# A change to a kernel

A Trainium2 kernel in raw Bass for eight cores. Each change is traced through the code before it is run; then its result is given, and at the end why.

## The inputs

From the reference program:

~~~python
kernel_name = 'mk_sandwich_d1_jaxref_2048_765626'
def setup_inputs(seed: int = 0):
    np.random.seed(seed)
    _w = jnp.asarray
    def _L0_attn_setup():
        import jax, jax.numpy as jnp
        import numpy as np
        D_MODEL = 2048
        N_HEADS = 16
        HEAD_DIM = D_MODEL // N_HEADS
        B, T = (2, 2048)
        key = jax.random.key(seed)
        ks = jax.random.split(key, 9)
        s = 0.02
        x = jax.random.normal(ks[0], (B, T, D_MODEL), dtype=jnp.float32)
        Wq = jax.random.normal(ks[1], (N_HEADS, D_MODEL, HEAD_DIM), dtype=jnp.float32) * s
        bq = jax.random.normal(ks[2], (N_HEADS, HEAD_DIM), dtype=jnp.float32) * s
        Wk = jax.random.normal(ks[3], (N_HEADS, D_MODEL, HEAD_DIM), dtype=jnp.float32) * s
        bk = jax.random.normal(ks[4], (N_HEADS, HEAD_DIM), dtype=jnp.float32) * s
        Wv = jax.random.normal(ks[5], (N_HEADS, D_MODEL, HEAD_DIM), dtype=jnp.float32) * s
        bv = jax.random.normal(ks[6], (N_HEADS, HEAD_DIM), dtype=jnp.float32) * s
        Wo = jax.random.normal(ks[7], (D_MODEL, D_MODEL), dtype=jnp.float32) * s
        bo = jax.random.normal(ks[8], (D_MODEL,), dtype=jnp.float32) * s
        return {'x': x, 'Wq': Wq, 'bq': bq, 'Wk': Wk, 'bk': bk, 'Wv': Wv, 'bv': bv, 'Wo': Wo, 'bo': bo}
    _L0_attn_in = _L0_attn_setup()
    def _L0_ffn_setup():
        import jax, jax.numpy as jnp
        import numpy as np
        EPS = 1e-07
        def per_token_quant_int8(x, eps=EPS):
            absmax = jnp.max(jnp.abs(x), axis=-1, keepdims=True)
            scale = jnp.maximum(absmax, eps) / 127.0
            q = jnp.clip(jnp.round(x / scale), -128, 127).astype(jnp.int8)
            return (q, scale)
        key = jax.random.key(seed)
        k1, k2, k3, k4 = jax.random.split(key, 4)
        B, S, IN, OUT = (4, 4096, 2048, 2048)
        x = jax.random.normal(k1, (B, S, IN), dtype=jnp.float32)
        weight = jax.random.randint(k2, (OUT, IN), -127, 128, dtype=jnp.int32).astype(jnp.int8)
        w_scale = jax.random.uniform(k3, (OUT, 1), dtype=jnp.float32) * 0.01 + 0.0001
        bias = jax.random.normal(k4, (OUT,), dtype=jnp.float32)
        return {'x': x, 'weight': weight, 'w_scale': w_scale, 'bias': bias}
    _L0_ffn_in = _L0_ffn_setup()
    _d = {
        "L0_attn_x": _L0_attn_in["x"],
        "L0_attn_Wq": _L0_attn_in["Wq"],
        "L0_attn_bq": _L0_attn_in["bq"],
        "L0_attn_Wk": _L0_attn_in["Wk"],
        "L0_attn_bk": _L0_attn_in["bk"],
        "L0_attn_Wv": _L0_attn_in["Wv"],
        "L0_attn_bv": _L0_attn_in["bv"],
        "L0_attn_Wo": _L0_attn_in["Wo"],
        "L0_attn_bo": _L0_attn_in["bo"],
        "L0_ffn_weight": _L0_ffn_in["weight"],
        "L0_ffn_w_scale": _L0_ffn_in["w_scale"],
        "L0_ffn_bias": _L0_ffn_in["bias"],
    }
    _x0 = _d["L0_attn_x"]
    _d["L0_attn_x"] = jax.random.normal(jax.random.fold_in(jax.random.key(seed), 1), (4, 4096, 2048), dtype=_x0.dtype)
    del _x0
    return _d
~~~

## The kernel

This version passes the check below. Parts that the changes do not touch are left out, as marked.

~~~python
import contextlib
import numpy as np
import ml_dtypes
import concourse.bass as bass
import concourse.mybir as mybir
from concourse.bass_utils import run_bass_kernel_spmd
F32 = mybir.dt.float32
BF16 = mybir.dt.bfloat16
I8 = mybir.dt.int8
ALU = mybir.AluOpType
AF = mybir.ActivationFunctionType
AX = mybir.AxisListType
LN_EPS = 1e-5
Q_EPS = 1e-7
ROUND = 12582912.0
T, C, H, D = 4096, 2048, 16, 128
NT = T // 128
KC = C // 128
NG = 4
SCALE = float(D) ** -0.5
# ... lines 21 to 30 stand in the diff
        self.q0 = queries[0][0]
        self.NQ = sum(n for _, n in queries)
        self.NJ = len(jobs)
        self.job_of = {job: j for j, job in enumerate(jobs)}
        self.last_k = max(j for j, (kind, _) in enumerate(jobs) if kind == "k")
        self.keys = []
        for a, n in queries:
            seen = [(s, 0, False) for s in range(self.NK) if tiles[s] < tiles[a]]
            self.keys.append(seen + [(a + i, i, True) for i in range(n)])
        self.steps = [(c, v) + k for c, ks in enumerate(self.keys) for v, k in enumerate(ks)]
        self.N = len(self.steps)
        self.first = [0]
        for ks in self.keys:
            self.first.append(self.first[-1] + len(ks))
        self.groups = [1 if ks[1][1] else 4 for ks in self.keys]
        self.masks = [0]
        for k in self.steps:
            self.masks.append(self.masks[-1] + k[4])
        self.batch, self.begin, self.ends = [], [], []
        for ks in self.keys:
            size = -(-len(ks) // -(-len(ks) // SB))
            for v in range(len(ks)):
# ... lines 53 to 56 left out
        self.o_fill = [min(136, max(0, 70 * (i - o_from) // (self.N - o_from)
                                    + max(0, 7 * (i - self.N)))) for i in range(self.N + END + 1)]
        assert self.o_fill[-1] == 136
        self.o_done = [min(i for i in range(self.N + END) if self.o_fill[i + 1] >= 17 * jj + 17)
                       for jj in range(8)]
        self.bounds = {}
        for j, (kind, c) in enumerate(jobs):
            if kind == "q":
                self.bounds[j] = ("q", c)
        for r, ks in enumerate(rounds):
            self.bounds[max(self.job_of[("k", c)] for c in ks)] = ("k", r)
        self.round_at = {c: (r, i) for r, ks in enumerate(rounds) for i, c in enumerate(ks)}
        cost = [1 + 2 * (queries if kind == "q" else chunks)[c][1]
                for kind, c in jobs for _ in range(KC)]
        room = [8 + queries[c][1] - q0 for c, _, _, q0, _ in self.steps[:-2]]
# ... lines 72 to 77 left out
        self.done = [min(i for i in range(self.N) if self.filler[i + 1] >= 16 * j + 16)
                     for j in range(self.NJ)]
        self.late = [2 if len(ks) <= 6 else 0 for ks in self.keys]
        self.split_at, self.comb_at = splits, combs
        for c in range(self.NC):
            assert splits[c] > self.first[c + 1] - 1 + LAG + self.late[c]
            assert combs[c] > splits[c] > (combs[c - 1] if c else combs[-1] - self.N)
        taken = {(x + d) % self.N for x in self.comb_at for d in (-2, -1, 0, 1, 2, 3)}
        near = {(x + 4) % self.N for x in self.comb_at}
        self.bound_at = {}
        for j in sorted(self.bounds):
            at = self.done[j] + 3
            limit = min(d for i, (kind, _) in enumerate(jobs) if kind == jobs[j][0]
                        for d in (self.done[i], self.done[i] + self.N) if d > self.done[j])
            while at % self.N in taken or (at % self.N in near and at + 1 < limit):
                at += 1
            taken |= {at % self.N, (at + 1) % self.N}
            self.bound_at[at] = j
        order = []
        for t in range(self.NK):
            order.append(("v", 0, t))
            if t >= V2_AT:
                order.append(("v", 1, t))
        order += [("v", 1, t) for t in range(V2_AT)]
        order += [("kq", 0, j) for j in range(self.NJ)]
        order += [("v", g, t) for g in (2, 3) for t in range(self.NK)]
        order += [("kq", h, j) for h in range(1, H) for j in range(self.NJ)]
        self.job_no = {job: n for n, job in enumerate(order)}
        self.v_jobs = [job for job in order if job[0] == "v"]
        self.v_no = {job[1:]: n for n, job in enumerate(self.v_jobs)}
        self.v_end = [1 + max(self.job_no[("v", g, t)] for t in range(self.NK))
                      for g in range(NG)]
        self.kq_end = [1 + self.job_no[("kq", h, self.NJ - 1)] for h in range(H)]
        uses = [("bound", 0, j) for j in sorted(self.bounds)]
        for g in range(H * self.N + LAG + 8):
            if self.comb_due(g):
                uses.append(("comb",) + self.comb_due(g))
# ... lines 115 to 122 stand in the diff
            if 1 <= h < H and i in self.bound_at:
                return h, self.bound_at[i]
        return None
    def comb_due(self, g):
        if g >= H * self.N:
            return (H - 1, self.NC - 1) if g == H * self.N + LAG + 3 else None
        for h in (g // self.N, g // self.N - 1):
            i = g - h * self.N
            if 0 <= h < H and i in self.comb_at:
                return h, self.comb_at.index(i)
        return None
    def split_due(self, g):
        for h in (g // self.N, g // self.N - 1):
            i = g - h * self.N
            if 0 <= h < H and i in self.split_at:
                return h, self.split_at.index(i)
        return None
    def sums_due(self, g):
        for late in (2, 0):
            u = g - LAG - late
            if 0 <= u < H * self.N and self.ends[u % self.N] and \
                    self.late[self.steps[u % self.N][0]] == late:
                return u
        return None
    def copy_due(self, g):
        for h in (g // self.N, g // self.N - 1):
            i = g - h * self.N
            if self.copies and 0 <= h < H and i in self.copies:
                return h, self.copies.index(i)
        return None
    def bounded_before(self, h, j):
        kind = self.jobs[j][0]
        before = [(g, i) for g in (h - 1, h) for i in self.bounds
                  if g >= 0 and self.bounds[i][0] == kind and (g, i) < (h, j)]
        return max(before) if before else None
    def xt(self, t, kc):
        a, n = next((a, n) for a, n in self.chunks if a <= t < a + n)
        return a * 128 * KC + kc * n * 128 + (t - a) * 128
    def frees(self, lo, hi):
        of = [j for j, (kind, c) in enumerate(self.jobs)
              for a, n in [(self.queries if kind == "q" else self.chunks)[c]]
              for x, m in self.chunks if x <= a < x + m
              if x * 128 * KC < hi and (x + m) * 128 * KC > lo]
        return max(of) if of else None
EVEN = [(0, 3), (3, 3), (6, 3), (9, 4), (13, 4), (17, 4)]
PLANS = [
    Plan(list(range(21)), EVEN, EVEN,
# ... lines 170 to 183 stand in the diff
NCM = max(p.NC for p in PLANS)
KQ = max(p.NK + p.NQ for p in PLANS) * 128
SEMS = (["id_in", "const_in", "cst", "rw_ok", "wqk0", "wqk1"]
        + ["wv%d%d" % (s, k) for s in range(2) for k in range(4)] + ["bv%d" % g for g in range(NG)]
        + ["x_in%d" % i for i in range(4)] + ["ws%d" % i for i in range(4)] + ["wc"]
        + ["bn_a", "sd_a", "rs_a", "nm_a", "ln_a", "tp_mm", "tp_ev"]
        + ["job_mm", "job_ev"] + ["vs%d" % i for i in range(4)] + ["vl0", "vl1"]
        + ["sq_ok", "misc_mm", "misc_rd", "kr_ok", "km_ok", "bt_ok", "pw_ok", "negb_ok"]
        + ["s_mm", "exp_ok", "mask_ok", "pv_mm", "den_mm", "hi_ok", "lo_ok", "rec_ok", "yc_ok", "y_ev"]
        + ["ys%d" % i for i in range(4)]
        + ["wo%d" % i for i in range(4)] + ["w8%d" % i for i in range(4)]
        + ["cw_in", "cf_in", "bo_in", "bo_a", "bo_ok", "yj0", "yj1", "xc0", "xc1", "xc2", "xc3"]
        + ["o_mm", "bn_o", "bn_c", "bn_l", "ag_a", "ag_c", "sd_c", "rs_c", "nm_c",
           "ln2", "x1_ok", "ln3", "am_ok", "sc_ok", "rc_ok", "qt_ok", "qn_ok", "qx0", "qx1",
           "f_mm", "f_ev", "fb_ok", "ln4", "res_ok", "tl_f", "tl_b", "ln5", "tl_ok",
           "out0", "out1", "out2", "out3", "out_l"])
class Seen:
    def __init__(self, eng, sems):
        self.eng, self.sems, self.top = eng, sems, {}
    def wait_ge(self, name, value):
        if value > self.top.get(name, 0):
            self.top[name] = value
            self.eng.wait_ge(self.sems[name], value)
def build_nc():
# ... lines 208 to 210 left out
    def dram(name, shape, dtype, kind=None):
        return (nc.dram_tensor(name, shape, dtype, kind=kind) if kind else
# ... lines 213 to 216 left out
    wv_p = dram("wv_p", [NG, 128, KC * 512], F32, "ExternalInput")
    wo_p = dram("wo_p", [4, 128, KC * 512], F32, "ExternalInput")
    w8_p = dram("w8_p", [4, 128, KC * 512], I8, "ExternalInput")
# ... lines 220 to 229 left out
    with contextlib.ExitStack() as top:
        S = {k: top.enter_context(nc.semaphore(k)) for k in SEMS}
        base = 8448
        area = base + 2 * KC * T
        KB = 1024
        def at(name, shape, dtype, off):
            return nc.alloc_sbuf_tensor_at(name, shape, dtype, offset=off)
        xT = at("xT", [128, KC * T], BF16, base)
        small = area
        tri = at("tri", [128, 128], BF16, small + 256)
# ... lines 240 to 266 left out
        A = area + 3 * KB
        wv = [at("wv%d" % s, [128, KC, 512], BF16, A + 16 * KB * s) for s in range(2)]
        xin = [at("xin%d" % i, [128, C], F32, A + o * KB) for i, o in enumerate((32, 40, 48, 76))]
        stage = at("stage", [128, 4, 4 * 512], F32, base + 24 * KC * 128 * 2)
# ... lines 271 to 275 left out
        wqk = [at("wqk0", [128, 2, KC, 128], BF16, A + 76 * KB),
               at("wqk1", [128, 2, KC, 128], BF16, A + 68 * KB)]
        v_sb = [at("v_sb%d" % p, [128, NKM, 128], BF16, A + 8 * KB * p) for p in range(2)]
        kq = [at("kq0", [128, KQ], BF16, A + 32 * KB), at("kq1", [128, KQ], BF16, A + 16 * KB)]
# ... lines 280 to 284 left out
        P = at("P", [128, RP, 512], BF16, A + 50 * KB)
# ... lines 286 to 292 left out
        bohl = at("bohl", [128, C], BF16, A + 40 * KB)
        qn = at("qn", [128, C], BF16, A + 44 * KB)
        fo = at("fo", [128, C], F32, A + 48 * KB)
        qx0 = at("qx0", [128, KC, 128], BF16, A + 64 * KB)
        late = base + 14 * KC * 512
        qx1 = [at("qx1_%d" % i, [128, KC, 128], BF16, late + 4 * KB * i) for i in range(2)]
# ... lines 299 to 301 left out
        bof = at("bof", [128, C], F32, A + 68 * KB)
        ob = [at("ob0", [128, C], F32, A + 68 * KB), at("ob1", [128, C], F32, A + 76 * KB)]
        bn_o = [at("bno%d" % j, [128, 4, 6], F32, area + 2688 + 96 * j) for j in range(2)]
        bhi = at("bhi", [128, C], BF16, A + 44 * KB)
# ... lines 306 to 309 left out
        def xt_cols(pl, t0, n, kc):
            o = pl.xt(t0, kc)
            return xT[:, o:o + n * 128]
        def xt_half(pl, t, u):
            n = (pl.xt(t, 1) - pl.xt(t, 0)) // 128
            o = pl.xt(t, 8 * u)
            first = next(a for a, m in pl.chunks if a <= t < a + m)
            o -= (t - first) * 128
            return xT[:, o:o + 8 * n * 128].rearrange("p (k n) -> p k n", n=n * 128)[
                :, :, (t - first) * 128:(t - first) * 128 + 128]
        def k_cols(pl, h, a, n):
            return kq[h % 2][:, a * 128:(a + n) * 128]
        def q_cols(pl, h, a, n):
            o = (pl.NK + a - pl.q0) * 128
            return kq[h % 2][:, o:o + n * 128]
        def wo_cols(n, kc):
            o = (7 - n) * KC * 512 + kc * 512
            return xT[:, o:o + 512]
        def w8_cols(n, kc):
            o = (3 - n) * KC * 512 + kc * 512
            return xT[:, o:o + 512]
# ... lines 331 to 339 left out
        def sync_program(sp, pl):
            w = Seen(sp, S)
            NK, NQ, NC, N = pl.NK, pl.NQ, pl.NC, pl.N
            def load_y(j):
                c = next(c for c, (a, m) in enumerate(pl.queries) if j < a - pl.q0 + m)
                if j >= 2:
                    w.wait_ge("o_mm", 4 * (j - 1))
                else:
                    w.wait_ge("s_mm", (H - 1) * N)
                for i in range(4):
                    w.wait_ge("ys%d" % i, 16 * len(range(i, (H - 1) * NC + c + 1, 4)))
                sp.dma_start(out=yj[:, j % 2, :, :], in_=yt_h[j, :, :, :]
                             ).then_inc(S["yj%d" % (j % 2)], 16)
            def load_xc(j):
                if j >= 4:
                    w.wait_ge("out%d" % (j % 4), 16 * (j // 4))
                if j == 0:
                    w.wait_ge("y_ev", H * NC - 1)
                t = pl.q0 + j
                sp.dma_start(out=x1[j % 4][:, :], in_=x_seq[t * 128:(t + 1) * 128, :]
                             ).then_inc(S["xc%d" % (j % 4)], 16)
            def transpose(j):
# ... lines 362 to 364 left out
                elif j >= 1:
                    w.wait_ge("f_mm", 4 * j)
                else:
                    w.wait_ge("y_ev", H * NC)
# ... lines 369 to 380 left out
            def store_v(g, t):
                n = pl.v_no[(g, t)]
                w.wait_ge("job_ev", pl.job_no[("v", g, t)] + 1)
# ... lines 384 to 399 left out
            sp.dma_start(out=tri[:, :], in_=masks_in[:, 128:256]).then_inc(S["const_in"], 16)
# ... lines 401 to 419 left out
            for h in range(H):
                if h >= 1 and h + 1 < H:
                    load_v(sp, w, pl, h + 1)
                if h == H - 2:
                    w.wait_ge("job_mm", pl.kq_end[H - 2])
                    sp.dma_start(out=bof[0:1, :], in_=bo_row).then_inc(S["bo_in"], 16)
                    sp.dma_start(out=bof[32:33, :], in_=bo_row).then_inc(S["bo_in"], 16)
                for c, (a, m) in enumerate(pl.queries):
                    n = h * pl.NC + c
                    if h == H - 1 and c == NC - 1:
# ... lines 430 to 437 left out
                    sp.dma_start(
                        out=yt_h[a - pl.q0:a - pl.q0 + m, :, h, :].rearrange("t d q -> d t q"),
# ... lines 440 to 445 left out
            for i in range(4):
                w.wait_ge("ys%d" % i, 16 * len(range(i, H * NC, 4)))
# ... lines 448 to 470 left out
        def load_v(sp, w, pl, h):
# ... lines 472 to 475 left out
            if h < 2:
                w.wait_ge("job_mm", pl.v_end[2])
# ... lines 478 to 483 left out
            w.wait_ge("res_ok", j + 1)
            sp.dma_start(out=out_t[j * 128:(j + 1) * 128, :], in_=x1[j % 4][:, :]
                         ).then_inc(S["out%d" % (j % 4)], 16)
        def gpsimd_program(g, pl):
            w = Seen(g, S)
            NC, N = pl.NC, pl.N
            def load_wv(grp, k):
                s = grp % 2
                g.dma_start(out=wv[s][:, 4 * k:4 * k + 4, :],
                            in_=wv_p[grp, :, k * 2048:(k + 1) * 2048]
                            ).then_inc(S["wv%d%d" % (s, k)], 16)
            def load_wqk(h):
                p = 0 if h == 0 else (h - 1) % 2
                if h == 1:
                    w.wait_ge("job_mm", pl.kq_end[0])
                if h == 2:
                    w.wait_ge("job_ev", pl.v_end[3])
                    for i in range(4):
                        w.wait_ge("vs%d" % i, 16 * len(range(i, NG * pl.NK, 4)))
                if h >= 3:
                    w.wait_ge("job_mm", pl.kq_end[h - 2])
# ... lines 505 to 511 stand in the diff
                    w.wait_ge("pw_ok", n)
                g.tensor_tensor(bt[:, :], qm[:, c:c + 1], km[:, h % 2:h % 2 + 1], ALU.mult
                                ).then_inc(S["bt_ok"], 1)
                w.wait_ge("bt_ok", n + 1)
                if n >= 1:
                    w.wait_ge("negb_ok", n)
                g.tensor_tensor(pw[:, :], bt[:, :], half[:, :], ALU.pow).then_inc(S["pw_ok"], 1)
                w.wait_ge("pw_ok", n + 1)
                if h >= 2:
                    w.wait_ge("exp_ok", (h - 1) * N)
# ... lines 522 to 528 stand in the diff
                    g.tensor_copy(wv[grp][:, 4 * k:4 * k + 4, :],
                                  stage[:, k, :].rearrange("p (k n) -> p k n", n=512)
                                  ).then_inc(S["wc"], 1)
            w.wait_ge("ln_a", pl.NK)
            load_wqk(0)
            for grp in range(2, NG):
                w.wait_ge("job_mm", pl.v_end[grp - 2])
# ... lines 536 to 579 stand in the diff
                for n in range(4):
                    part = ffn(pl, j)[:, n * 512:(n + 1) * 512]
                    w.wait_ge("f_ev", 4 * j + n + 1)
                    g.tensor_tensor(part, part, fb[:, n * 512:(n + 1) * 512], ALU.add
                                    ).then_inc(S["fb_ok"], 1)
        def tensor_program(pe, pl):
            w = Seen(pe, S)
            NK, NQ, NJ, NC, N = pl.NK, pl.NQ, pl.NJ, pl.NC, pl.N
            def transposes(t):
                w.wait_ge("ln_a", t + 1)
                for u in (2 * t, 2 * t + 1):
                    if u >= 4:
                        w.wait_ge("tp_ev", u - 3)
                    for k in range(8):
                        kc = (u % 2) * 8 + k
                        mm = pe.transpose(tp[:, u % 4, k * 128:(k + 1) * 128],
                                          xln[:, t % 2, kc * 128:(kc + 1) * 128], ident[:, :])
                    mm.then_inc(S["tp_mm"], 1)
            def open_job(job):
                if job >= 2:
                    w.wait_ge("job_ev", job - 1)
                return JOB + job % 2
            def v_job(grp, t):
                b = open_job(pl.job_no[("v", grp, t)])
                w.wait_ge("tp_ev", 2 * t + 2)
                for kc in range(KC):
# ... lines 606 to 609 left out
                    mm = pe.matmul(ps[:, b, :], xt_cols(pl, t, 1, kc), wv[grp % 2][:, kc, :],
                                   start=(kc == 0), stop=(kc == KC - 1))
                mm.then_inc(S["job_mm"], 1)
            def kq_matmul(h, m):
                j, kc = m // 16, m % 16
                kind, c = pl.jobs[j]
                a, n = (pl.queries if kind == "q" else pl.chunks)[c]
                p = 0 if h == 0 else (h - 1) % 2
                job = pl.job_no[("kq", h, j)]
# ... lines 619 to 621 left out
                mm = pe.matmul(ps[:, JOB + job % 2, 0:n * 128],
                               wqk[p][:, 0 if kind == "q" else 1, kc, :],
                               xt_cols(pl, a, n, kc), start=(kc == 0), stop=(kc == 15))
                if kc == 15:
                    mm.then_inc(S["job_mm"], 1)
            def open_misc(*use):
                if pl.misc[use] >= 1:
                    w.wait_ge("misc_rd", pl.misc[use])
            def bound_sums(h, j):
                kind, i = pl.bounds[j]
                w.wait_ge("sq_ok", h * NJ + j + 1)
                open_misc("bound", h, j)
                if kind == "q":
                    m = 128 * pl.queries[i][1]
                    mm = pe.matmul(ps[:, MISC, 0:m], ones[:, :], sqq[:, 0:m],
                                   start=True, stop=True)
                else:
                    ks = pl.rounds[i]
                    m = 128 * pl.chunks[ks[0]][1]
# ... lines 641 to 643 left out
                mm.then_inc(S["misc_mm"], 1)
            def scores(s):
                h, i = s // N, s % N
                c, v, kt, q0, _ = pl.steps[i]
                a, n = pl.queries[c]
                if v == 0:
                    j = max(pl.job_of[("q", c)], pl.last_k)
                    w.wait_ge("job_ev", pl.job_no[("kq", h, j)] + 1)
                if s >= 2:
                    w.wait_ge("exp_ok", s - 1)
                pe.matmul(ps[:, S_BANK + s % 2, q0 * 128:n * 128], k_cols(pl, h, kt, 1),
                          q_cols(pl, h, a + q0, n - q0), start=True, stop=True
                          ).then_inc(S["s_mm"], 1)
            def values(s):
                h, i = s // N, s % N
                c, v, kt, q0, masked = pl.steps[i]
                m = 128 * pl.queries[c][1]
                n = h * NC + c
                if masked:
                    w.wait_ge("mask_ok", h * pl.masks[N] + pl.masks[i + 1])
                else:
                    w.wait_ge("exp_ok", s + 1)
                if v == 0:
                    w.wait_ge("vl%d" % (h % 2), 16 * (h // 2 + 1))
                    if n >= 2:
                        w.wait_ge("yc_ok" if pl.copies else "y_ev", n - 1)
                pe.matmul(ps[:, Y_BANK + n % 2, q0 * 128:m], v_sb[h % 2][:, kt, :],
                          P[:, s % RP, q0 * 128:m], start=(v == 0),
                          stop=(v == len(pl.keys[c]) - 1)).then_inc(S["pv_mm"], 1)
            def sums(s):
                h, i = s // N, s % N
                c, v = pl.steps[i][:2]
                m = 128 * pl.queries[c][1]
                n, gr = h * NC + c, pl.groups[c]
                if pl.begin[i] == 0 and n >= 1:
                    w.wait_ge("lo_ok", n)
                for u in range(pl.begin[i], v + 1):
                    q0, q = pl.keys[c][u][1], u % gr
                    mm = pe.matmul(ps[32 * q:32 * q + 32, DEN, q0 * 128:m], ones[:, 0:32],
                                   P[:, (s - v + u) % RP, q0 * 128:m],
                                   start=(u < gr), stop=(u >= len(pl.keys[c]) - gr))
                mm.then_inc(S["den_mm"], 1)
            def combine(h, c):
                r, m = 32 * pl.groups[c], 128 * pl.queries[c][1]
                w.wait_ge("lo_ok", h * NC + c + 1)
                open_misc("comb", h, c)
                pe.matmul(ps[:, MISC, 0:m], ones[0:r, :], hilo[0:r, 0:m], start=True, stop=True
                          ).then_inc(S["misc_mm"], 1)
            def o_matmul(m):
                jj, k = m // 17, m % 17
                j, n = jj // 4, jj % 4
                job = pl.kq_end[H - 1] + jj
                if k == 0:
# ... lines 697 to 699 left out
                    w.wait_ge("bo_ok", 1)
                    w.wait_ge("wo%d" % n, 64)
                    pe.matmul(ps[:, JOB + job % 2, :], sel2[:, :],
                              bohl[:, n * 512:(n + 1) * 512], start=True, stop=False)
# ... lines 704 to 719 left out
            for j in range(NJ):
                for kc in range(KC):
                    kq_matmul(0, 16 * j + kc)
                if j - 2 in pl.bounds:
                    bound_sums(0, j - 2)
            for grp in range(2, NG):
                for t in range(NK):
                    v_job(grp, t)
                    if grp == 2 and t < 2 and NJ - 2 + t in pl.bounds:
                        bound_sums(0, NJ - 2 + t)
            for s in range(H * N + END):
# ... lines 731 to 747 left out
                if pl.sums_due(s) is not None:
                    sums(pl.sums_due(s))
            for kind, j in tile_order(pl):
                if kind == "o":
                    w.wait_ge("yj%d" % (j % 2), 16 * (j // 2 + 1))
                    if j == 2:
                        w.wait_ge("exp_ok", H * N)
                    else:
                        w.wait_ge("ln2", j)
                    for n in range(4):
                        if j == 2 and n == 2:
                            w.wait_ge("yc_ok" if pl.copies else "y_ev", H * NC)
                        pe.matmul(ps[:, n, :], sel2[:, :], bohl[:, n * 512:(n + 1) * 512],
# ... lines 761 to 765 left out
                else:
                    w.wait_ge("qx%d" % (j % 2), 16 * (j // 2 + 1))
                    if j == 0:
                        w.wait_ge("lo_ok", H * NC)
                        w.wait_ge("misc_rd", len(pl.misc))
                        w.wait_ge("job_ev", pl.kq_end[H - 1] + 8)
                    if j == NQ - 1:
                        w.wait_ge("ln2", NQ)
                    for n in range(4):
                        w.wait_ge("w8%d" % n, 16)
                        if 1 <= j < NQ - 1:
                            w.wait_ge("f_ev", 4 * (j - 1) + n + 1)
                        for kc in range(KC):
                            mm = pe.matmul(ps[:, n if j == NQ - 1 else 4 + n, :],
                                           qx(pl, j)[:, kc, :], w8_cols(n, kc),
                                           start=(kc == 0), stop=(kc == KC - 1))
                        mm.then_inc(S["f_mm"], 1)
        def scalar_program(a, pl):
            w = Seen(a, S)
            NK, NQ, NC, N = pl.NK, pl.NQ, pl.NC, pl.N
# ... lines 786 to 817 left out
            def copy_values(h, c):
                n, m = h * NC + c, 128 * pl.queries[c][1]
                w.wait_ge("pv_mm", h * N + pl.first[c + 1])
# ... lines 821 to 824 left out
            for s in range(H * N):
                h, i = s // N, s % N
                c, v, _, q0, _ = pl.steps[i]
                m = 128 * pl.queries[c][1]
                if v == 0:
                    w.wait_ge("negb_ok", h * NC + pl.bound_order.index(c) + 1)
                w.wait_ge("s_mm", s + 1)
                if s < RP:
                    for r in range(4):
                        w.wait_ge("vs%d" % r, 16 * len(range(r, NG * NK, 4)))
                else:
                    r = s - RP
                    w.wait_ge("pv_mm", r + 1)
                    w.wait_ge("den_mm", (r // N) * pl.NB + pl.batch[r % N] + 1)
                k = (h % 2) * NC + c
                a.activation(P[:, s % RP, q0 * 128:m], ps[:, S_BANK + s % 2, q0 * 128:m],
                             AF.Exp, bias=negb[:, k:k + 1], scale=SCALE).then_inc(S["exp_ok"], 1)
# ... lines 842 to 860 left out
            for j in range(NQ):
# ... lines 862 to 866 left out
                if j < 2:
                    w.wait_ge("job_ev", pl.kq_end[H - 1] + 4 * j + 4)
# ... lines 869 to 894 left out
        def vector_program(v, pl):
            w = Seen(v, S)
            NK, NQ, NJ, NC, N = pl.NK, pl.NQ, pl.NJ, pl.NC, pl.N
# ... lines 898 to 904 left out
            v.memset(c127[:, :], 127.0).then_inc(S["bo_a"], 1)
            w.wait_ge("bo_a", 1)
            v.reciprocal(r127[:, :], c127[:, :]).then_inc(S["bo_a"], 1)
            w.wait_ge("bo_a", 2)
# ... lines 909 to 923 left out
            def norm_scalars(i, tag):
# ... lines 925 to 928 left out
                v.tensor_scalar(c_nm[:, b:b + 1], mv[:, 0:1], c_rs[:, b:b + 1], -1.0,
                                ALU.mult, ALU.mult).then_inc(S["nm_" + tag], 1)
# ... lines 931 to 957 left out
            def x_end(t):
# ... lines 959 to 964 left out
                v.tensor_scalar(c_nm[:, b:b + 1], mva[:, t % 2, 0:1], c_rs[:, b:b + 1], -1.0,
                                ALU.mult, ALU.mult).then_inc(S["nm_a"], 1)
            def v_out(grp, t):
                n, job = pl.v_no[(grp, t)], pl.job_no[("v", grp, t)]
                w.wait_ge("job_mm", job + 1)
# ... lines 970 to 975 left out
            def kq_out(h, j):
                kind, c = pl.jobs[j]
                a, n = (pl.queries if kind == "q" else pl.chunks)[c]
                job, b = pl.job_no[("kq", h, j)], h if kind == "q" else H + h
                w.wait_ge("job_mm", job + 1)
                if h >= 2 and j == 0:
                    w.wait_ge("s_mm", (h - 1) * N)
                if kind == "q":
# ... lines 984 to 989 left out
                if pl.bounded_before(h, j):
                    w.wait_ge("misc_mm", pl.misc[("bound",) + pl.bounded_before(h, j)] + 1)
                v.tensor_tensor(src, dst, dst, ALU.mult).then_inc(S["sq_ok"], 1)
            def bound_max(h, j):
                kind, i = pl.bounds[j]
                use = pl.misc[("bound", h, j)]
                w.wait_ge("misc_mm", use + 1)
                if kind == "q":
                    m = 128 * pl.queries[i][1]
                    n = h * NC + pl.bound_order.index(i)
                    if n >= NC:
                        w.wait_ge("bt_ok", n - NC + 1)
                    v.tensor_reduce(qm[:, i:i + 1], ps[:, MISC, 0:m], AX.X, ALU.max
                                    ).then_inc(S["misc_rd"], 1)
                    return
                m = 128 * pl.chunks[pl.rounds[i][0]][1]
                v.tensor_reduce(kr[:, i:i + 1], ps[:, MISC, 0:m], AX.X, ALU.max
                                ).then_inc(S["misc_rd"], 1)
                if i == 0:
                    return
                w.wait_ge("misc_rd", use + 1)
                v.tensor_tensor(km1[:, :], kr[:, 0:1], kr[:, 1:2], ALU.max).then_inc(S["kr_ok"], 1)
                w.wait_ge("kr_ok", 3 * h + 1)
                for q in range(4):
                    last = v.tensor_copy(kq4[0:32, q:q + 1], km1[32 * q:32 * q + 32, :])
                last.then_inc(S["kr_ok"], 1)
                w.wait_ge("kr_ok", 3 * h + 2)
                v.tensor_reduce(kq4[32:64, 0:1], kq4[0:32, :], AX.X, ALU.max
                                ).then_inc(S["kr_ok"], 1)
                w.wait_ge("kr_ok", 3 * h + 3)
                if h >= 2:
                    w.wait_ge("bt_ok", (h - 1) * NC)
# ... lines 1022 to 1035 stand in the diff
                if n >= 1:
                    w.wait_ge("misc_mm", pl.misc[("comb", (n - 1) // NC, (n - 1) % NC)] + 1)
                v.tensor_scalar(hi[0:r, 0:m], ps[0:r, DEN, 0:m], row1[0:r, :], None, ALU.mult
                                ).then_inc(S["hi_ok"], 1)
                w.wait_ge("hi_ok", n + 1)
                v.scalar_tensor_tensor(hilo[0:r, 0:m], ps[0:r, DEN, 0:m], row01[0:r, :],
                                       hi[0:r, 0:m], ALU.mult, ALU.subtract
                                       ).then_inc(S["lo_ok"], 1)
            def invert(h, c, part):
                n, m = h * NC + c, 128 * pl.queries[c][1]
                use = pl.misc[("comb", h, c)]
                if part == 0:
                    w.wait_ge("misc_mm", use + 1)
                    if n >= 1:
                        w.wait_ge("y_ev", n)
                    v.reciprocal(rb[:, 0:m // 2], ps[:, MISC, 0:m // 2]).then_inc(S["rec_ok"], 1)
                    return
                v.reciprocal(rb[:, m // 2:m], ps[:, MISC, m // 2:m]).then_inc(S["misc_rd"], 1)
                w.wait_ge("rec_ok", n + 1)
                w.wait_ge("misc_rd", use + 1)
                if n >= 4:
                    w.wait_ge("ys%d" % (n % 4), 16 * (n // 4))
                if pl.copies:
                    w.wait_ge("yc_ok", n + 1)
                    v.tensor_tensor(yT[:, n % 4, 0:m], ysb[n % 2][:, 0:m], rb[:, 0:m], ALU.mult
                                    ).then_inc(S["y_ev"], 1)
                    return
                w.wait_ge("pv_mm", h * N + pl.first[c + 1])
                v.tensor_tensor(yT[:, n % 4, 0:m], ps[:, Y_BANK + n % 2, 0:m], rb[:, 0:m], ALU.mult
                                ).then_inc(S["y_ev"], 1)
            def o_out(jj):
                j, n = jj // 4, jj % 4
                job = pl.kq_end[H - 1] + jj
                src = ps[:, JOB + job % 2, :]
                w.wait_ge("o_mm", jj + 1)
                w.wait_ge("bo_ok", 1)
# ... lines 1072 to 1080 left out
                if t + 3 < NK:
                    x_end(t + 3)
                if t + 4 < NK:
                    x_begin(t + 4)
                if t >= V2_AT:
                    v_out(1, t)
            w.wait_ge("const_in", 32)
            w.wait_ge("ln_a", NK)
            w.wait_ge("tp_mm", 2 * NK)
            v.memset(hi[:, :], 0.0)
            v.memset(hilo[:, :], 0.0)
            for t in range(V2_AT):
                v_out(1, t)
            for j in range(NJ):
                if j - 2 in pl.bounds:
                    bound_max(0, j - 2)
                kq_out(0, j)
            for grp in range(2, NG):
                for t in range(NK):
                    v_out(grp, t)
                    if grp == 2 and t < 2 and NJ - 2 + t in pl.bounds:
                        bound_max(0, NJ - 2 + t)
# ... lines 1103 to 1110 stand in the diff
                        if pl.done[j] == i:
                            kq_out(h + 1, j)
                if s >= 1 and pl.comb_due(s - 1):
                    invert(*pl.comb_due(s - 1), 0)
                if s >= 2 and pl.comb_due(s - 2):
                    invert(*pl.comb_due(s - 2), 1)
                if s >= 1 and pl.bound_due(s - 1):
                    bound_max(*pl.bound_due(s - 1))
                if pl.split_due(s):
                    split_sums(*pl.split_due(s))
                for jj in range(8):
                    if s - 1 - (H - 1) * N == pl.o_done[jj]:
                        o_out(jj)
            def quant_scale(j):
                w.wait_ge("ln3", j + 1)
                v.tensor_reduce(d_am[:, :], wrk[:, :], AX.X, ALU.max, apply_absolute_value=True
                                ).then_inc(S["am_ok"], 1)
                w.wait_ge("am_ok", j + 1)
                v.tensor_scalar(insc[:, j:j + 1], d_am[:, :], Q_EPS, r127[:, :], ALU.max,
                                ALU.mult).then_inc(S["sc_ok"], 1)
                w.wait_ge("sc_ok", j + 1)
                v.reciprocal(d_rc[:, j % 2:j % 2 + 1], insc[:, j:j + 1]).then_inc(S["rc_ok"], 1)
            def quant_out(j):
# ... lines 1134 to 1136 left out
                else:
                    w.wait_ge("bo_ok", 1)
                v.tensor_scalar(qn[:, :], wrk[:, :], ROUND, None, ALU.subtract
                                ).then_inc(S["qn_ok"], 1)
            def f_out(j, n):
# ... lines 1142 to 1146 left out
                v.scalar_tensor_tensor(ffn(pl, j)[:, n * 512:(n + 1) * 512], ps[:, 4 + n, :],
                                       insc[:, j:j + 1], wsc[:, n * 512:(n + 1) * 512],
                                       ALU.mult, ALU.mult).then_inc(S["f_ev"], 1)
# ... lines 1150 to 1165 left out
            def tail_part(n):
                part = wrk[:, n * 512:(n + 1) * 512]
                w.wait_ge("f_mm", 4 * NQ - 3 + n)
                v.scalar_tensor_tensor(part, ps[:, n, :], insc[:, NQ - 1:NQ],
                                       wsc[:, n * 512:(n + 1) * 512], ALU.mult, ALU.mult
# ... lines 1171 to 1173 left out
                v.tensor_tensor(part, part, fb[:, n * 512:(n + 1) * 512], ALU.add
                                ).then_inc(S["tl_b"], 1)
                w.wait_ge("tl_b", n + 1)
                v.bn_stats(bn_o[0][:, n, :], part).then_inc(S["bn_l"], 1)
            last = (H - 1, NC - 1)
# ... lines 1179 to 1191 left out
            w.wait_ge("y_ev", H * NC)
            w.wait_ge("exp_ok", H * N)
            w.wait_ge("pv_mm", H * N)
            w.wait_ge("den_mm", H * pl.NB)
            w.wait_ge("misc_mm", len(pl.misc))
# ... lines 1197 to 1266 left out
        with nc.Block() as blk:
            blk.sync(sync)
            blk.gpsimd(gpsimd)
            blk.tensor(tensor)
            blk.scalar(scalar)
            blk.vector(vector)
    return nc
def make_in_maps(x, Wq, bq, Wk, bk, Wv, bv, Wo, bo, w8, w_scale, fbias):
    bf = ml_dtypes.bfloat16
    B = x.shape[0]
    def per_head(w):
        return np.ascontiguousarray(
            w.reshape(H, KC, 128, D).transpose(0, 2, 1, 3).reshape(H, 128, C))
    def per_group(w):
        return np.ascontiguousarray(
            w.reshape(KC, 128, 4, 512).transpose(2, 1, 0, 3).reshape(4, 128, KC * 512))
    wq_p, wk_p = per_head(Wq), per_head(Wk)
    wv_p = per_group(Wv.transpose(1, 0, 2).reshape(C, H * D))
    wo_p = per_group(Wo)
    w8_p = per_group(w8.T)
# ... lines 1287 to 1292 left out
    tri = np.triu(np.ones((128, 128), np.float32))
    in_maps = []
    for core in range(2 * B):
        b, h = divmod(core, 2)
        perm = PLANS[h].tiles + [t for t in range(NT) if t not in PLANS[h].tiles]
        rows = np.concatenate([np.arange(t * 128, (t + 1) * 128) for t in perm])
        in_maps.append({
            "x_seq": np.ascontiguousarray(x[b][rows]),
            "place": np.array([[h]], np.int32),
            "wq_p": wq_p, "wk_p": wk_p, "wv_p": wv_p, "wo_p": wo_p, "w8_p": w8_p,
            "bqk_cols": bqk, "bv_b": bv_b, "bo_row": bo_row, "wsc_b": wsc_b, "fbias_b": fb_b,
            "masks_in": np.concatenate([eye, tri], axis=1).astype(bf),
        })
    return in_maps
def assemble_out(results, B):
    out = np.empty((B, T, C), np.float32)
    for core in range(2 * B):
        b, h = divmod(core, 2)
        pl = PLANS[h]
        o = np.asarray(results[core]["out"])
        for j in range(pl.NQ):
            t = pl.tiles[pl.q0 + j]
# ... lines 1315 to 1334 left out
~~~

## The check

Each version is built for the chip and then run in the instruction-level simulator with its race detector on. The run must end, and the outputs must be finite and agree with the reference within bounds. A version can fail by a data race, a semaphore race, a deadlock, NaN or inf, wrong values, a read of memory that it has not written, or a refusal by the build. The simulator fills memory that was never written with NaN and refuses most reads of bytes that still belong to an earlier tile.

## Change 1, to the kernel above

~~~diff
--- before.py
+++ after.py
@@ -21,10 +21,13 @@
 LAG = 3
 END = 10
 RP = 16
+WQK_AT = 12
+W8_AT = 9
 SB = 10
 V2_AT = 17
 class Plan:
-    def __init__(self, tiles, chunks, queries, jobs, rounds, copies, o_from, splits, combs):
+    def __init__(self, tiles, chunks, queries, jobs, rounds, copies, o_from, splits, combs,
+                 negs, wo_at, bias_at):
         self.tiles, self.chunks, self.queries, self.jobs = tiles, chunks, queries, jobs
         self.rounds, self.copies = rounds, copies
         self.NK, self.NC = len(tiles), len(queries)
@@ -115,8 +118,23 @@
             if self.bound_due(g):
                 uses.append(("bound",) + self.bound_due(g))
         self.misc = {use: n for n, use in enumerate(uses)}
-        self.bound_order = [self.bounds[j][1] for j in sorted(self.bounds)
-                            if self.bounds[j][0] == "q"]
+        self.negs, self.wo_at, self.bias_at = negs, wo_at, bias_at
+        self.bound_order = sorted(range(self.NC), key=lambda c: negs[c])
+        for c in range(self.NC):
+            assert negs[c] >= self.bound_at_of("q", c) + 2
+            assert negs[c] >= max(self.bound_at_of("k", r) for r in range(len(rounds))) + 2
+            assert negs[c] < self.N + self.first[c]
+        for n in range(4):
+            j = self.frees((7 - n) * KC * 512, (8 - n) * KC * 512)
+            assert j is None or wo_at[n] >= self.done[j] + 2
+    def bound_at_of(self, kind, i):
+        return next(at for at, j in self.bound_at.items() if self.bounds[j] == (kind, i))
+    def neg_due(self, g):
+        for h in (g // self.N, g // self.N + 1):
+            i = g - (h - 1) * self.N
+            if 1 <= h < H and i in self.negs:
+                return h, self.negs.index(i)
+        return None
     def bound_due(self, g):
         for h in (g // self.N + 1, g // self.N):
             i = g - (h - 1) * self.N
@@ -170,14 +188,16 @@
          [("q", 0), ("k", 5), ("k", 4), ("k", 3), ("q", 5), ("q", 4), ("q", 3),
           ("k", 0), ("k", 1), ("k", 2), ("q", 1), ("q", 2)],
          [[5, 4, 3], [0, 1, 2]], [6, 14, 21, 34, 51, 72], 30,
-         [10, 15, 21, 34, 51, 72], [14, 19, 25, 38, 55, 78]),
+         [10, 15, 21, 34, 51, 72], [14, 19, 25, 38, 55, 78],
+         [64, 69, 73, 79, 80, 81], [18, 22, 33, 39], [13, 18, 20, 22]),
     Plan(list(range(20, 32)) + list(range(20)),
          [(4 * c, 4) for c in range(8)],
          [(1, 3), (4, 4), (8, 4)],
          [("q", 0), ("k", 7), ("k", 6), ("k", 5), ("k", 4), ("k", 3),
           ("k", 0), ("k", 1), ("k", 2), ("q", 1), ("q", 2)],
          [[7, 6, 5, 4], [3, 0, 1, 2]], None, 46,
-         [27, 55, 87], [30, 58, 90]),
+         [27, 55, 87], [30, 58, 90],
+         [75, 86, 88], [25, 29, 33, 39], [13, 26, 28, 31]),
 ]
 NKM = max(p.NK for p in PLANS)
 NQM = max(p.NQ for p in PLANS)
@@ -505,7 +525,7 @@
                 g.dma_start(out=wqk[p][:, 0, :, :], in_=wq_p[h, :, :]).then_inc(S["wqk%d" % p], 16)
                 g.dma_start(out=wqk[p][:, 1, :, :], in_=wk_p[h, :, :]).then_inc(S["wqk%d" % p], 16)
             def bound(h, c):
-                n = h * NC + bound_order.index(c)
+                n = h * NC + pl.bound_order.index(c)
                 w.wait_ge("misc_rd", pl.misc[("bound", h, pl.job_of[("q", c)])] + 1)
                 w.wait_ge("km_ok", 4 * (h + 1))
                 if n >= 1:
@@ -522,7 +542,47 @@
                 s = (h % 2) * NC + c
                 g.tensor_scalar(negb[:, s:s + 1], pw[:, :], -SCALE, None, ALU.mult
                                 ).then_inc(S["negb_ok"], 1)
-            bound_order = pl.bound_order
+            def load_wo(n, k):
+                o = (7 - n) * KC * 512
+                j = pl.frees(o, o + KC * 512)
+                if j is not None:
+                    w.wait_ge("job_mm", pl.job_no[("kq", H - 1, j)] + 1)
+                g.dma_start(out=xT[:, o + k * 2048:o + (k + 1) * 2048],
+                            in_=wo_p[n, :, k * 2048:(k + 1) * 2048]).then_inc(S["wo%d" % n], 16)
+            def load_w8(n):
+                o = (3 - n) * KC * 512
+                w.wait_ge("job_mm", pl.kq_end[H - 1])
+                g.dma_start(out=xT[:, o:o + KC * 512], in_=w8_p[n, :, :]
+                            ).then_inc(S["w8%d" % n], 16)
+            def split_bias(part):
+                if part == 0:
+                    w.wait_ge("s_mm", (H - 1) * N)
+                    w.wait_ge("sq_ok", H * pl.NJ)
+                    w.wait_ge("misc_mm", max(n for use, n in pl.misc.items()
+                                             if use[:2] == ("bound", H - 1)) + 1)
+                    g.memset(bohl[:, :], 0.0).then_inc(S["bo_a"], 1)
+                    return
+                w.wait_ge("mask_ok", (H - 1) * pl.masks[N] + pl.masks[pl.bias_at[part]])
+                w.wait_ge("bo_a", part + 2)
+                if part == 1:
+                    w.wait_ge("bo_in", 32)
+                    g.tensor_copy(bhi[32:33, :], bof[32:33, :]).then_inc(S["bo_a"], 1)
+                elif part == 2:
+                    g.tensor_copy(bohl[0:1, :], bof[0:1, :]).then_inc(S["bo_a"], 1)
+                else:
+                    g.tensor_tensor(bohl[32:33, :], bof[32:33, :], bhi[32:33, :], ALU.subtract
+                                    ).then_inc(S["bo_ok"], 1)
+                    w.wait_ge("bo_ok", 1)
+                    return
+                w.wait_ge("bo_a", part + 3)
+            def mask(s):
+                h, i = s // N, s % N
+                _, _, _, q0, masked = pl.steps[i]
+                if not masked:
+                    return
+                w.wait_ge("exp_ok", s + 1)
+                blk = P[:, s % RP, q0 * 128:q0 * 128 + 128]
+                g.tensor_tensor(blk, blk, tri[:, :], ALU.mult).then_inc(S["mask_ok"], 1)
             for grp in range(2):
                 for k in range(4):
                     w.wait_ge("ws%d" % k, 16 * (grp + 1))
@@ -536,44 +596,25 @@
                 for k in range(4):
                     load_wv(grp, k)
             w.wait_ge("cst", 1)
-            for c in bound_order:
+            for c in pl.bound_order:
                 bound(0, c)
             load_wqk(1)
-            for h in range(H):
-                if h + 2 < H:
+            for s in range(H * N):
+                h, i = s // N, s % N
+                if h + 2 < H and i == WQK_AT:
                     load_wqk(h + 2)
-                if h + 1 == H - 1:
+                if h == H - 2:
                     for n in range(4):
-                        o = (7 - n) * KC * 512
-                        j = pl.frees(o, o + KC * 512)
-                        if j is not None:
-                            w.wait_ge("job_mm", pl.job_no[("kq", H - 1, j)] + 1)
-                        for k in range(4):
-                            g.dma_start(out=xT[:, o + k * 2048:o + (k + 1) * 2048],
-                                        in_=wo_p[n, :, k * 2048:(k + 1) * 2048]
-                                        ).then_inc(S["wo%d" % n], 16)
-                if h + 1 < H:
-                    for c in bound_order:
-                        bound(h + 1, c)
-            w.wait_ge("job_mm", pl.kq_end[H - 1])
-            for n in range(4):
-                o = (3 - n) * KC * 512
-                g.dma_start(out=xT[:, o:o + KC * 512], in_=w8_p[n, :, :]
-                            ).then_inc(S["w8%d" % n], 16)
-            w.wait_ge("s_mm", (H - 1) * N)
-            w.wait_ge("sq_ok", H * pl.NJ)
-            w.wait_ge("misc_mm", max(n for use, n in pl.misc.items()
-                                     if use[:2] == ("bound", H - 1)) + 1)
-            w.wait_ge("negb_ok", H * NC)
-            g.memset(bohl[:, :], 0.0).then_inc(S["bo_a"], 1)
-            w.wait_ge("bo_a", 3)
-            w.wait_ge("bo_in", 32)
-            g.tensor_copy(bhi[32:33, :], bof[32:33, :]).then_inc(S["bo_a"], 1)
-            w.wait_ge("bo_a", 4)
-            g.tensor_copy(bohl[0:1, :], bof[0:1, :]).then_inc(S["bo_a"], 1)
-            w.wait_ge("bo_a", 5)
-            g.tensor_tensor(bohl[32:33, :], bof[32:33, :], bhi[32:33, :], ALU.subtract
-                            ).then_inc(S["bo_ok"], 1)
+                        if 0 <= i - pl.wo_at[n] < 4:
+                            load_wo(n, i - pl.wo_at[n])
+                if h == H - 1:
+                    if i in pl.bias_at:
+                        split_bias(pl.bias_at.index(i))
+                    if 0 <= i - W8_AT < 4:
+                        load_w8(i - W8_AT)
+                if pl.neg_due(s):
+                    bound(*pl.neg_due(s))
+                mask(s)
             w.wait_ge("bo_ok", 1)
             w.wait_ge("cf_in", 16)
             for j in range(pl.NQ - 1):
@@ -1022,14 +1063,6 @@
                 for q in range(4):
                     v.tensor_copy(km[32 * q:32 * q + 32, h % 2:h % 2 + 1], kq4[32:64, 0:1]
                                   ).then_inc(S["km_ok"], 1)
-            def mask(s):
-                h, i = s // N, s % N
-                _, _, _, q0, masked = pl.steps[i]
-                if not masked:
-                    return
-                w.wait_ge("exp_ok", s + 1)
-                blk = P[:, s % RP, q0 * 128:q0 * 128 + 128]
-                v.tensor_tensor(blk, blk, tri[:, :], ALU.mult).then_inc(S["mask_ok"], 1)
             def split_sums(h, c):
                 n, r, m = h * NC + c, 32 * pl.groups[c], 128 * pl.queries[c][1]
                 w.wait_ge("den_mm", h * pl.NB + pl.batch[pl.first[c + 1] - 1] + 1)
@@ -1103,8 +1136,6 @@
             for i in range(4):
                 w.wait_ge("vs%d" % i, 16 * len(range(i, NG * NK, 4)))
             for s in range(H * N + 1):
-                if s >= 1:
-                    mask(s - 1)
                 h, i = (s - 1) // N, (s - 1) % N
                 if s >= 1 and h + 1 < H:
                     for j in range(NJ):
~~~

### Trace

1. Hunks in order.
 - Constants `WQK_AT`, `W8_AT`; Plan gains `negs`, `wo_at`, `bias_at`.
 - `bound_order` becomes the order of `negs`; asserts, `bound_at_of` and `neg_due` are added.
 - Numbers are given for both plans.
 - `bound` on gpsimd uses `pl.bound_order` (`qm`, `km`, `bt`, `pw`, `negb`).
 - gpsimd gains `load_wo`, `load_w8` (xT; `wo*`, `w8*`), `split_bias` (`bohl`, `bhi`; `bo_a`, `bo_ok`) and `mask` (`P`, `tri`; `mask_ok`).
 - gpsimd's per-head loop becomes a per-step loop.
 - `mask` and its call leave the vector program.

2. Sizes of the loops. Plan 0 has key counts 3, 6, 9, 13, 17, 21, so N=69 and `first` = 0, 3, 9, 18, 31, 48, 69. Plan 1: tile 21 sees 21 tiles plus 3 = 24, then 28, then 32, so N=84 and `first` = 0, 24, 52, 84.

3. Do the new asserts hold? The filler lines are left out; a proportional spread of `cost` over `room` gives an estimate. Plan 0 room totals 764 and job costs add to 96 units. Job 4 ends near 342, step 31, and `wo_at[2]`=33. Job 5 ends near 414, step 37, and `wo_at[3]`=39. Job k2 ends at step 57, its bound at 60, and `negs[0]`=64. Bound q1 lands near 65 against 69, and q2 near 69 to 71 against 73. Plan 1 room totals 950 over 97 units. Job 4 ends at step 37, `wo_at[3]`=39; k2's bound is near 70 against 75; q2 is near 84 against 88. `negs[c] < N + first[c]` holds: 64<69, 69<72, 73<78, 79<87; 75<84, 86<108, 88<136. The estimates agree with the limits, though two are exact fits.

4. Does `neg_due` reach each bound once? For h = g//N+1, i = g%N; for h = g//N, i = g%N+N. Residues are 64, 0, 4, 10, 11, 12 for plan 0 and 75, 2, 4 for plan 1, all distinct. First: g=64 gives (1, 0). Last: g=15·69+12 gives (15, 5); plan 1 ends at 15·84+4. Head 0 is issued before the loop. Every (h, c) is covered and in `bound_order` order, so `n` rises by one per call.

5. Can exp starve for negb? Activation at `v == 0` waits `negb_ok` at `h * NC + pl.bound_order.index(c) + 1`. For head 1, c=1, the exp is s=72 and the bound is issued at gpsimd step 69, before `mask(69)`. That bound waits `misc_rd` of a sum placed at least two steps earlier (the assert). Tensor at that earlier step needs only masks already issued by gpsimd. At g=64 the same holds with room of five steps. No cycle.

6. Buffer reuse in the bounds. `negb` column `(h % 2) * NC + c` was read by head h-2, covered by `exp_ok (h-1)*N`, which is met by the time of step (h-1)N+64. `qm[:, i]` is rewritten by `bound_max(h, ...)` after `bt_ok n-NC+1`, where n uses the same new order. Could vector block there? Plan 0's q5 bound falls near step 34, and the previous head's `bound(h-1, 5)` is issued at step 12. q0's falls near 8, against step 64 one head earlier. `km` waits `bt_ok (h-1)*NC`, reached at step 12 of head h-2. These close.

7. `mask` on gpsimd. Operands are bf16 in SBUF, 128 columns, no PSUM, which the Trainium skill's GPSIMD page requires. Write of `P` follows `w.wait_ge("exp_ok", s + 1)`. `values` waits `mask_ok` at `h * pl.masks[N] + pl.masks[i + 1]`; gpsimd walks s upward and increments once per masked step, so the number matches. Slot reuse: exp of s waits `pv_mm r+1` for r=s-16, and that matmul waited for the mask. The same pool-engine warning about cores reading each other's partitions does not bite: the multiply is lane by lane on `P` and `tri`.

8. Who orders `tri` for gpsimd, which has no printed `const_in` wait? Vector executes `w.wait_ge("const_in", 32)` before any `kq_out`. Scores wait `job_ev` of those jobs, exp waits `s_mm`, and the mask waits `exp_ok`. The load is ordered before the first mask.

9. What did vector lose with the `exp_ok` waits? `kq_out` waits `s_mm (h-1)*N` itself. `split_sums`, `invert` and `o_out` carry their own waits on `den_mm`, `misc_mm`, `pv_mm` and `o_mm`. After the loop `exp_ok H*N` and `pv_mm H*N` are waited, and the last `pv_mm` follows every mask. Some lines of `o_out` and of the tail are left out; nothing printed depends on the removed wait.

10. wqk loads. At h'=0, i=12, `load_wqk(2)` keeps its `job_ev` and `vs*` waits. At h'=1, `load_wqk(3)` waits `kq_end[1]`, whose matmuls are issued before step N. The middle trip h'=7 waits `kq_end[7]` the same way. The last, h'=13, loads head 15 into wqk0, used from step 14N. `wqk1` last serves head 14, and bof over it waits `kq_end[14]`. Closed.

11. wo loads at h=14. Plan 0, n=0 and 1 start at elements 57344 and 49152, past 43008, so `frees` gives None; the early `stage` there was read long before. n=2 waits job 4 and n=3 job 5. Each tile gets 4 DMAs of 16, and the reader waits 64. w8 at h=15, i=9..12, waits `kq_end[15]`, met at step 15N; the reader waits 16 each.

12. `split_bias`. Part 0 at i=13 waits `s_mm 15N`, `sq_ok` and the last bound of head 15, which lies at about 15N+0..3. Tensor reaches it without mask 13. `bohl` at A+40K overlaps kq0 (11008 bytes from A+32K), last read by head 14's scores: covered by `s_mm`. `bo_a` is 2 from vector; memset makes 3; part 1 waits 3 and makes 4; part 2 waits 4 and makes 5; part 3 waits 5 and raises `bo_ok`. The `mask_ok` wait counts `masks[bias_at[part]]`, exactly the masks issued before that step, so it cannot wait for itself.

13. Was the removed `negb_ok H*NC` needed? The last bound is issued at i=12 or 4, before part 0. Its final op reads `pw` and writes `negb`; their addresses are in omitted lines. No printed line puts them in `bohl` or `bhi`.

14. When is `bo_ok` needed? Tensor's o filler starts from step 30 (plan 0) and 46 (plan 1); part 3 is issued at 22 and 31. `ob0` overlaps `bof`, and `o_out` waits `bo_ok 1`. No cycle.

15. Weighing: every moved access keeps a wait. The riskiest is gpsimd's in-place write of `P`, closed by `w.wait_ge("exp_ok", s + 1)` before it and the `mask_ok` wait in `values` after it. The residual risk is the tight placement asserts and the unseen addresses. The forecast is a pass.

Verdict before the run: it passes the check (chance of passing: 86 in 100).

### Result

The version passed the check. It also gave the right result on a Trainium2 chip.

## Why change 1 passed

A near version failed with a data race:

~~~text
RaceCondition: Serialization hazard (Pool instruction with Q7 core 2 reading SBUF partitions 32-47 then Pool instruction with Q7 core 0 reading SBUF partitions 32-47): the earlier instruction is Pool instruction #685 and engine Pool is only synchronized with Pool instructions through #682 when the current instruction issues; two Q7 cores both reading, or both writing, the same 16 SBUF partitions at the same time can corrupt data and hang the Pool engine (seen on trn2 hardware). Make the Pool engine wait for the earlier instruction's completion before it issues the current one.
Earlier instruction:
[cut]
~~~

From that version to this one:

~~~diff
--- before.py
+++ after.py
@@ -563,4 +563,5 @@
                     g.memset(bohl[:, :], 0.0).then_inc(S["bo_a"], 1)
                     return
+                w.wait_ge("mask_ok", (H - 1) * pl.masks[N] + pl.masks[pl.bias_at[part]])
                 w.wait_ge("bo_a", part + 2)
                 if part == 1:
@@ -572,4 +573,7 @@
                     g.tensor_tensor(bohl[32:33, :], bof[32:33, :], bhi[32:33, :], ALU.subtract
                                     ).then_inc(S["bo_ok"], 1)
+                    w.wait_ge("bo_ok", 1)
+                    return
+                w.wait_ge("bo_a", part + 3)
             def mask(s):
                 h, i = s // N, s % N
~~~

It could most easily have broken where Pool changes its start partition. The simulator's message gives the rule: two Q7 cores both reading, or both writing, the same 16 partitions need a completion wait between the instructions, and its core 0 on partitions 32-47 shows that cores are counted from the operand's start. `mask` starts at partition 0, so core 2 reads 32-47. `g.tensor_copy(bhi[32:33, :], bof[32:33, :])` starts at 32, so core 0 reads 32-47.

In plan 0, part 0 issues the memset at step 13, steps 15, 16 and 17 are masked, and part 1 comes at 18. In plan 1 the memset is at 13, masks at 21 to 23, part 1 at 26. The `bo_a` wait of 3 reaches only the memset. The near version's gap from #682 to #685 fits these three masks, so #685 is likely the third. The added `mask_ok` wait, `masks[pl.bias_at[part]]`, closes that gap.

`w.wait_ge("bo_ok", 1)` inside part 3 guards the reverse order, before the next mask at step 27 or 48. `w.wait_ge("bo_a", part + 3)` only moves forward a wait that the next part's `part + 2` already made, since no mask lies between parts 1 and 3 in either plan. No run shows the reverse hazard alone (not run).

The trace in hindsight. The forecast was right, but the trace did not reach the riskiest point. Step 7 considered only cores within `P` and `tri`, step 12 treated the `mask_ok` wait merely as one that "cannot wait for itself", and step 15 named the write of `P`. None mentioned start partition 32 against 0. Two details are false, though neither changes the forecast. Step 6 puts q0's bound of plan 0 near step 8, but steps 7 to 28 are in `taken` through `combs`, so the placement loop moves it past 28, to about step 30. That is still after the previous head's `bound` for q0. Step 3 counts two exact fits, but its own figures give three: 31 against 33, 37 against 39, and 37 against 39 in plan 1.

Step 3 rested on an estimate over left-out filler lines, and the build's success settles its asserts. Step 13 rested on unseen addresses. The removed `negb_ok` wait is also covered for Q7 order: the last bound (step 12 or 4) precedes the memset that `bo_a` 3 waits for. The passes settle the doubts in steps 9 and 13 for this version.

To carry over. When full-height work moves onto the Pool queue among instructions whose operands start at another partition, map Q7 cores from each start partition.
